# A change to a kernel

A Trainium2 kernel in raw Bass. Each change is traced through the code before it is run; then its result is given, and at the end why.

## The inputs

The reference program's inputs, by name, type and shape:

~~~text
x: float32 [6250, 96]
src: int32 [206250]
dst: int32 [206250]
edge_attr_32: float32 [206250, 32]
L0_gnn_W1_msg: float32 [96, 96]
L0_gnn_W1_edge: float32 [32, 96]
L0_gnn_W1_root: float32 [96, 96]
L0_gnn_b1: float32 [96]
L0_gnn_W2_msg: float32 [96, 96]
L0_gnn_W2_edge: float32 [32, 96]
L0_gnn_W2_root: float32 [96, 96]
L0_gnn_b2: float32 [96]
L1_gnn_W_self1: float32 [96, 96]
L1_gnn_W_neigh1: float32 [96, 96]
L1_gnn_b1: float32 [96]
L1_gnn_W_self2: float32 [96, 96]
L1_gnn_W_neigh2: float32 [96, 96]
L1_gnn_b2: float32 [96]
~~~

## The kernel

This version passes the check below. Parts that the changes do not touch are left out, as marked.

~~~python
import concourse.bass as bass
from concourse import mybir
from contextlib import ExitStack
N = 6250
D = 96
DA = 32
E = 206250
P = 128
CHUNK = P
CPG = 4
GROUP = CPG * CHUNK
GPI = 4
TURN = GPI * GROUP
TURNS = -(-E // TURN)
EP = TURNS * TURN
CHUNKS = EP // CHUNK
GROUPS = EP // GROUP
B = 10
H = B // 2
NT = -(-N // (B * P)) * B
NTURNS = NT // B
HALVES = NT // H
FULL = N // P
REST = N - FULL * P
HI = FULL + 1
PADN = NT * P - 1
ZROW = EP
BIG = 3.3895313892515355e38
EPS = 1e-5
CONVS = 4
MAXC = (0, 1)
WIN = 8
WCH = 4
WIN_CAP = WCH * CHUNK
KEYS = HI * WIN
WB = 7
NWIN = -(-N // WIN)
KB = GPI
KB_STEP = WB - KB
# ... lines 40 to 45 stand in the diff
               w_msg1, w_edge1, w_root1, b1, w_msg2, w_edge2, w_root2, b2,
               s_self1, s_neigh1, sb1, s_self2, s_neigh2, sb2, out):
    fp32 = mybir.dt.float32
    bf16 = mybir.dt.bfloat16
    fp16 = mybir.dt.float16
    i32 = mybir.dt.int32
# ... lines 52 to 54 left out
    ds = bass.ds
    table = nc.dram_tensor("table", (NT * P, D), fp32, kind="Internal").ap()
    scanned_rows = nc.dram_tensor("scanned_rows", (EP + 7, D), fp32, kind="Internal").ap()
    masks = nc.dram_tensor("masks", (2, EP), bf16, kind="Internal").ap()
    slabs = nc.dram_tensor("slabs", (NT, P, HI * P), bf16, kind="Internal").ap()
    ctx = ExitStack()
    with ctx:
        def sb(name, shape, dt=fp32, scope=ctx):
            return scope.enter_context(nc.sbuf_tensor(name, shape, dt))
        def sem(name):
            return ctx.enter_context(nc.semaphore(name))
        ident = sb("ident", [P, P])
# ... lines 67 to 70 left out
        epsc = sb("epsc", [P, 1])
        win_node = sb("win_node", [P, WB], i32)
        win_node_f = sb("win_node_f", [P, WB])
# ... lines 74 to 80 stand in the diff
        deg = sb("deg", [P, NT])
        inv_deg = sb("inv_deg", [P, NT])
        end_row = sb("end_row", [P, NT], i32)
        end_idx = sb("end_idx", [P, B], i32)
# ... lines 85 to 91 stand in the diff
        mv = sb("mv", [P, 2, H, 2])
        std = sb("std", [P, 2, H])
        rstd = sb("rstd", [P, 2, H])
        shift = sb("shift", [P, 2, H])
        featT = sb("featT", [D + 1, 2, H * P])
        msg = sb("msg", [P, B, D])
        row_i = row_first[:, :].bitcast(i32)
# ... lines 99 to 103 left out
        early = ExitStack()
        with early:
            bad = sb("bad", [P, 2], scope=early)
            bad_w = sb("bad_w", [P, WB], scope=early)
# ... lines 108 to 114 stand in the diff
            with lists:
                dst_i = sb("dst_i", [P, CHUNKS], i32, lists)
                line = sb("line", [P, CHUNKS], i32, lists)
# ... lines 118 to 128 stand in the diff
        with sparse:
            idx = sb("idx", [P, GPI, CPG], i32, sparse)
            rows = sb("rows", [P, GPI, CPG, D], scope=sparse)
            attr = sb("attr", [P, GROUP], scope=sparse)
            mask = sb("mask", [D, GPI, GROUP], bf16, sparse)
            scan = sb("scan", [D, GPI, GROUP], scope=sparse)
            back = sb("back", [P, GPI, CPG * D], scope=sparse)
            hot_lo = sb("hot_lo", [P, GPI * CPG, P], bf16, sparse)
# ... lines 137 to 145 stand in the diff
        ps_back = [psum[:, j, :] for j in (2, 3)]
        ps_win = [psum[:, j, :] for j in (4, 5)]
        ps_deg = psum[:, 6, :]
        ps_cum = psum[:, 7, :]
        ps_turned = [psum[:, j:j + 2, :].rearrange("p a b -> p (a b)") for j in (0, 4)]
        ps_m = [psum[:, j, :] for j in (2, 3)]
        ps_r = [psum[:, j, :] for j in (6, 7)]
        weights_in = sem("weights_in")
        edges_in = sem("edges_in")
        nodes_in = sem("nodes_in")
        zeroed = sem("zeroed")
        masks_made = sem("masks_made")
        masks_stored = sem("masks_stored")
        pool_const = sem("pool_const")
        dve_step = sem("dve_step")
        pool_passed = sem("pool_passed")
        rows_in = sem("rows_in")
        dve_passed = sem("dve_passed")
        act_passed = sem("act_passed")
# ... lines 165 to 170 left out
        rows_known = sem("rows_known")
# ... lines 172 to 182 left out
        slab_stored = sem("slab_stored")
# ... lines 184 to 193 left out
        agg_in = [sem(f"agg_in{h}") for h in range(2)]
        feats_made = sem("feats_made")
        feats_turned = sem("feats_turned")
# ... lines 197 to 203 stand in the diff
        norm_made = sem("norm_made")
        resid_made = sem("resid_made")
        part2_made = sem("part2_made")
        parts_made = sem("parts_made")
        agg_used = sem("agg_used")
        nexts_in = sem("nexts_in")
        lines_in = sem("lines_in")
        slab_in = [sem(f"slab_in{j}") for j in range(SLABS)]
        dense_made = sem("dense_made")
        dense_used = sem("dense_used")
# ... lines 214 to 220 stand in the diff
            return i * GPI + (c * GROUPS + g)
        def win_no(i, c, w):
            return i * GPI + (c * CSLABS * 4 * GPI + w)
        @block.sync
        def _(sp):
            def store_table(c):
                with sp.Fori(0, NTURNS) as i:
                    for h in range(2):
                        sp.wait_ge(prods_taken, half_no(i, c, h) + 3)
                        sp.dma_start(
                            table[ds(i * (B * P) + h * H * P, H * P), :].rearrange("(t p) d -> p t d", p=P),
                            msg[:, h * H:(h + 1) * H, :]).then_inc(table_stored[h], 16)
            def edge_loads(c):
                with sp.Fori(0, TURNS) as i:
                    for g in range(GPI):
                        if g == 0 and c in MAXC:
                            sp.wait_ge(msgs_made, group_no(i, c, GPI))
                            sp.dma_start(attr[:, :], attr_t[ds(i * P, P), :]).then_inc(attr_in, 16)
# ... lines 239 to 276 stand in the diff
            edge_loads(1)
            sp.wait_ge(ok_known, 1)
# ... lines 279 to 287 stand in the diff
                    edge_loads(c)
        @block.gpsimd
        def _(pool):
            def gather_edges(c):
                pool.wait_ge(table_stored[0], 16 * NTURNS * (c + 1) + 16)
                pool.wait_ge(table_stored[1], 16 * NTURNS * (c + 1) + 16)
# ... lines 294 to 325 left out
            def split_messages():
                with pool.Fori(0, NTURNS) as i:
                    for h in range(2):
# ... lines 329 to 331 left out
                        pool.wait_ge(prods_taken, half_no(i, 3, h) + 3)
                        pool.sem_inc(pool_passed, 1)
                        pool.tensor_tensor(m, m, part[0], ALU.subtract).then_inc(resid_made, 1)
                        pool.wait_ge(resid_made, n + (NTURNS + 1))
                        pool.wait_ge(part2_made, n + (NTURNS + 1))
                        pool.sem_inc(pool_passed, 1)
                        pool.tensor_tensor(part[2], m, part[1], ALU.subtract).then_inc(parts_made, 1)
# ... lines 339 to 345 stand in the diff
            pool.memset(zrow[:, :], 0.0)
            pool.memset(w_edge[0][:, :, :], 0.0)
            pool.memset(w_edge[1][:, :, :], 0.0)
# ... lines 349 to 351 left out
            pool.memset(ident[:, :], 0.0).then_inc(pool_const, 1)
            pool.wait_ge(pool_const, 1)
            pool.affine_select(out=ident[:, :], in_=ident[:, :], compare_op=ALU.not_equal, fill=1.0,
                               base=0, pattern=[[-1, P]], channel_multiplier=1)
# ... lines 356 to 362 stand in the diff
            gather_keys(1)
            gather_ends(0)
            pool.wait_ge(rows_known, 2)
            pool.affine_select(out=bad_w[:, :], in_=bad_w[:, :], compare_op=ALU.is_ge, fill=0.0,
                               base=NWIN - 1, pattern=[[-P, WB]], channel_multiplier=-1).then_inc(rows_known, 1)
# ... lines 368 to 376 left out
                    gather_ends(c)
        @block.scalar
        def _(act):
# ... lines 380 to 388 stand in the diff
                th = ds(i * B + h * H, H)
                m = ps_m[h][:, 0:H * D].rearrange("p (t d) -> p t d", d=D)
                slot = msg[:, h * H:(h + 1) * H, :]
                act.wait_ge(prods_made, n + 3)
                if form == "stored":
                    act.wait_ge(table_stored[h], (i + p * NTURNS) * 16 + 16)
                    nc.scalar.copy(slot, m).then_inc(prods_taken, 1)
                if form == "kept":
                    act.sem_inc(act_passed, 1)
                    nc.scalar.copy(kept[:, th, :], m)
                    nc.scalar.copy(hparts[0][:, th, 0:D], m).then_inc(prods_taken, 1)
                if form == "split":
                    act.wait_ge(parts_made, half_no(i, 0, h) + (NTURNS - 1))
# ... lines 402 to 412 stand in the diff
            def normalize(i, p, h):
                act.wait_ge(norm_made, half_no(i, p // 2, h) + 1)
                act.wait_ge(feats_turned, half_no(i, p, h) + 1)
# ... lines 416 to 422 stand in the diff
                def step(turned, normed, taken):
                    if normed and p in (0, 2):
                        deviation(normed[0], p, normed[1])
                    copy_turned(turned[0], p, turned[1], ps_turned[turned[1]])
                    if normed and p in (0, 2):
                        normalize(normed[0], p, normed[1])
                    if taken:
                        copy_products(taken[0], p, taken[1], form)
                if p in (0, 2):
                    deviation(0, p, 0)
                    normalize(0, p, 0)
                step((0, 0), (0, 1), None)
                with act.Fori(0, NTURNS - 1) as i:
                    step((i, 1), (i + 1, 0), (i, 0))
                    step((i + 1, 0), (i + 1, 1), (i, 1))
                step((NTURNS - 1, 1), None, (NTURNS - 1, 0))
                copy_products(NTURNS - 1, p, 1, form)
            def split_kept():
                with act.Fori(0, NTURNS) as i:
# ... lines 442 to 452 stand in the diff
                        act.wait_ge(out_made, i * 2 + (h + 1))
                        act.dma_start(out[ds(i * (B * P) + h * H * P, H * P), :].rearrange("(t p) d -> p t d", p=P),
                                      xs[:, ds(i * B + h * H, H), :]).then_inc(out_stored, 16)
                last = (NTURNS - 1) * B
                act.wait_ge(out_made, HALVES - 1)
                act.dma_start(out[last * P:(last + H) * P, :].rearrange("(t p) d -> p t d", p=P),
                              xs[:, last:last + H, :]).then_inc(out_stored, 16)
                act.wait_ge(out_made, HALVES)
# ... lines 461 to 493 left out
            def edge_loop_slabs(c):
                edge_turn(0, c, with_keys=True)
                with act.Fori(0, CSLABS) as j:
# ... lines 497 to 499 left out
                    act.dma_start(slabs[ds(j + c * CSLABS, 1), :, :].rearrange("a p n -> p (a n)"),
                                  new_slab[:, :, :].rearrange("p k d -> p (k d)")).then_inc(slab_stored, 16)
            def copy_keys(c, b):
                act.wait_ge(keys_turned, c * KB + b + 1)
                for o, bank in ((keyT, 0), (loT, 1)):
                    last = nc.scalar.copy(
                        o[:, b * P * WCH:(b + 1) * P * WCH].rearrange("p (w r) -> p r w", r=WCH),
                        ps_win[bank].rearrange("p (r w) -> p r w", r=WCH))
                last.then_inc(keys_copied, 1)
# ... lines 509 to 528 stand in the diff
        def _(pe):
            def turn_half(i, p, h, banks, lag):
                n = half_no(i, p, h)
# ... lines 532 to 591 stand in the diff
                    bank = ps_msg[g % 2][0:D, :]
                    pe.wait_ge(scan_done, n + 3)
                    if c in MAXC:
# ... lines 595 to 598 left out
                    for k in range(CPG):
                        o = bank[:, k * CHUNK:(k + 1) * CHUNK]
                        if c in MAXC:
                            last = nc.tensor.matmul(o, rows[:, g, k, :], ident[:, :], start=False, stop=k == CPG - 1)
                        else:
                            last = nc.tensor.transpose(o, rows[:, g, k, :], ident[:, :])
                    last.then_inc(msgs_made, 1)
                def scan_out(g):
# ... lines 607 to 609 left out
                    for k in range(CPG):
                        last = nc.tensor.transpose(ps_back[g % 2][:, k * D:(k + 1) * D],
# ... lines 612 to 647 left out
            def turn_keys(c, b):
# ... lines 649 to 652 left out
                for bank, k in ((0, k_key), (1, k_lo)):
                    for r in range(WCH):
                        last = nc.tensor.transpose(ps_win[bank][:, r * P:(r + 1) * P], k[:, r, :], ident[:, :])
                last.then_inc(keys_turned, 1)
            pe.sem_inc(msgs_made, GPI)
# ... lines 658 to 670 stand in the diff
            pe.wait_ge(deg_copied, 1)
            nc.tensor.matmul(ps_cum[:, 0:NT], tri[:, :], deg[:, :], start=True, stop=True)
# ... lines 673 to 679 stand in the diff
            ok = pe.value_load(ok_i[0:1, 0:1])
# ... lines 681 to 688 stand in the diff
            with pe.Else():
                for c in (2, 3):
                    node_pass(c)
                    edge_loop(c)
        @block.vector
        def _(dve):
            steps = [0]
            def link(ins):
                ins.then_inc(dve_step, 1)
                steps[0] += 1
                dve.wait_ge(dve_step, steps[0])
            def bcast(v):
                return v.rearrange("p (t a) -> p t a", a=1).to_broadcast([P, H, D])
            def turns(per):
                base = steps[0]
                with dve.Fori(0, NTURNS) as i:
                    seen = [0]
                    def hop(ins):
                        ins.then_inc(dve_step, 1)
                        seen[0] += 1
                        dve.wait_ge(dve_step, i * (2 * per) + (base + seen[0]))
                    yield i, hop
                    assert seen[0] == 2 * per, seen[0]
                steps[0] = base + 2 * per * NTURNS
# ... lines 713 to 718 left out
            def sums(i, p, h, hop, dense):
                hb = slice(h * H, (h + 1) * H)
                th = ds(i * B + h * H, H)
                dve.wait_ge(roots_made, half_no(i, p, h) - (HALVES - 3))
                if dense:
                    add_parts(i, p, h)
                    dve.wait_ge(dense_used, i * B + ((p - 3) * NT + h * H + H + 2))
                else:
                    dve.wait_ge(agg_in[h], (i + (p - 1) * NTURNS + 1) * (16 * H))
                if p in (3, 4):
                    hop(nc.vector.tensor_tensor(cent[:, :, :], agg[:, hb, :], bcast(inv_deg[:, th]), ALU.mult))
                    hop(nc.vector.tensor_tensor(tmp[:, :, :], cent[:, :, :], root[:, th, :], ALU.add))
                else:
                    hop(nc.vector.tensor_tensor(tmp[:, :, :], agg[:, hb, :], root[:, th, :], ALU.add))
                if not dense:
                    dve.sem_inc(agg_used, 1)
            def norm(i, p, h, hop):
                k = half_no(i, p // 2, h)
                dve.sem_inc(dve_passed, 1)
                for s in range(H):
                    last = nc.vector.bn_stats(stats[:, s, :], xs[:, ds(i * B + (h * H + s), 1), :].rearrange("p t d -> p (t d)"))
                hop(last)
                dve.sem_inc(dve_passed, 1)
                for s in range(H):
                    last = nc.vector.bn_aggr(mv[:, h, s, :], stats[:, s, :])
                last.then_inc(var_made, 1)
                dve.wait_ge(std_made, k + 1)
                hop(nc.vector.reciprocal(rstd[:, h, :], std[:, h, :]))
# ... lines 747 to 759 stand in the diff
                            nc.vector.scalar_tensor_tensor(f, tmp[:, :, :], 0.01, tmp[:, :, :], ALU.mult, ALU.max).then_inc(feats_made, 1)
                        if p == 3:
                            nc.vector.tensor_scalar(f, tmp[:, :, :], 0.0, None, ALU.max).then_inc(feats_made, 1)
                        if p in (1, 3):
                            dve.wait_ge(feats_made, half_no(i, p, h) + 1)
# ... lines 765 to 771 stand in the diff
            def split_kept():
                part = [hparts[0][:, :, j * D:(j + 1) * D] for j in range(PARTS)]
                with dve.Fori(0, NTURNS) as i:
                    t = ds(i * B, B)
                    dve.wait_ge(prods_taken, half_no(i, 2, 1) + 3)
                    nc.vector.tensor_tensor(kept[:, t, :], kept[:, t, :], part[0][:, t, :], ALU.subtract).then_inc(resid_made, 1)
# ... lines 778 to 782 left out
            def edge_turn(i, c, quarter=None, with_keys=False):
                if c == 0:
# ... lines 785 to 790 left out
                    nc.vector.tensor_tensor(
# ... lines 792 to 794 left out
                        ALU.is_equal).then_inc(hot_made, 1)
                for g in range(GPI):
                    n = group_no(i, c, g)
                    if quarter is not None:
                        v = i - 1
                        dve.wait_ge(wins_made, win_no(v, c, g) + 1)
                        for r in range(WCH):
# ... lines 802 to 808 stand in the diff
                    dve.wait_ge(msgs_made, n + GPI + 1)
                    dve.wait_ge(back_made, n + 1)
                    dve.wait_ge(scan_done, n + GPI)
                    nc.vector.tensor_tensor_scan(
                        scan[:, g, :], mask[:, g, :], ps_msg[g % 2][0:D, :], scan[:, (g - 1) % GPI, GROUP - 1:GROUP],
                        ALU.add if c in MAXC else ALU.mult,
                        ALU.max if c in MAXC else ALU.add).then_inc(scan_done, 1)
# ... lines 816 to 822 left out
            def edge_loop_slabs(c):
                edge_turn(0, c, with_keys=True)
                with dve.Fori(0, CSLABS) as j:
                    for quarter in range(4):
# ... lines 827 to 849 stand in the diff
            dve.sem_inc(agg_used, 2)
            dve.sem_inc(back_copied, 2)
            dve.sem_inc(prods_taken, 2)
# ... lines 853 to 878 stand in the diff
            nc.vector.tensor_copy(hi_b[:, :], prev[:, :])
            link(nc.vector.tensor_scalar(line[:, :], dst_i[:, :], P - 1, None, ALU.bitwise_and))
            link(nc.vector.tensor_copy(lo_b[:, :], line[:, :]))
# ... lines 882 to 965 left out
~~~

## The check

Each version is built for the chip and then run in the instruction-level simulator with its race detector on. The run must end, and the outputs must be finite and agree with the reference within bounds. A version can fail by a data race, a semaphore race, a deadlock, NaN or inf, wrong values, a read of memory that it has not written, or a refusal by the build. The simulator fills memory that was never written with NaN and refuses most reads of bytes that still belong to an earlier tile. The race detector takes semaphore waits and drains, with what follows from them, as order. Queue order serves between TensorE's matmuls and transposes, except in the row-tile case below; on another engine it does not order a compute instruction's write after an earlier compute instruction's read, whatever the distance. It also counts as data races, when nothing orders them, two engines on one PSUM bank and 32-partition quadrant, reads included; two matmuls from different row tiles of one tiling mode into one bank and quadrant; and two Pool instructions in which different Q7 cores both read or both write the same 16 partitions, the cores being counted from each operand's start partition. A wait on an engine's compute instruction covers its earlier compute instructions. Most reads of SBUF or PSUM bytes last written under another tensor's name are refused, padding included.

## Change 1, to the kernel above

~~~diff
--- before.py
+++ after.py
@@ -40,6 +40,7 @@
 CSLABS = NT // 2
 DEG_CAP = 256
 SLABS = 5
+FREE_SLABS = 3
 PARTS = 3
 EROWS = CHUNKS + WCH
 def gnn_kernel(nc: bass.Bass, x, src_t, dst_t, dst_line, edges_packed, attr_t,
@@ -74,7 +75,7 @@
         row_first = sb("row_first", [P, CHUNKS])
         w_cat = [sb(f"w_cat{c}", [D + 1, 2 * D]) for c in range(CONVS)]
         w_edge = [sb(f"w_edge{c}", [P, GPI, D]) for c in MAXC]
-        iota_k = sb("iota_k", [P, KEYS], fp16)
+        iota_k = sb("iota_k", [P, KEYS + 1], fp16)
         src_i = sb("src_i", [P, CHUNKS + GPI * CPG], i32)
         xs = sb("xs", [P, NT, D])
         root = sb("root", [P, NT, D])
@@ -85,7 +86,7 @@
         row_at = sb("row_at", [P, 2, WB])
         row_idx = sb("row_idx", [P, WB, WCH], i32)
         agg = sb("agg", [P, B, D])
-        feat = sb("feat", [P, B, D])
+        feat = sb("feat", [P, B, D + 1])
         tmp = sb("tmp", [P, H, D])
         cent = sb("cent", [P, H, D])
         stats = sb("stats", [P, H, 6])
@@ -108,7 +109,7 @@
             bad_d = sb("bad_d", [P, HI], scope=early)
             krow = sb("krow", [P, KB, WCH, 2 * CHUNK], i32, early)
             k_loc = sb("k_loc", [P, WCH, CHUNK], i32, early)
-            k_a = sb("k_a", [P, WCH, CHUNK], i32, early)
+            k_s = sb("k_s", [P, WCH, CHUNK], i32, early)
             k_key = sb("k_key", [P, WCH, CHUNK], scope=early)
             k_lo = sb("k_lo", [P, WCH, CHUNK], scope=early)
             lists = ExitStack()
@@ -118,11 +119,11 @@
                 prev = sb("prev", [P, CHUNKS], i32, lists)
                 hi_b = sb("hi_b", [P, CHUNKS], bf16, lists)
                 lo_b = sb("lo_b", [P, CHUNKS], bf16, lists)
-                mask_max = sb("mask_max", [P, CHUNKS], bf16, lists)
-                mask_sum = sb("mask_sum", [P, CHUNKS], bf16, lists)
-                iota_i = k_loc[:, :, :].rearrange("p r e -> p (r e)")[:, 0:KEYS]
+                row_flag = sb("row_flag", [P, CHUNKS], scope=lists)
+                mask_max = row_flag[:, :].bitcast(bf16)[:, 0:CHUNKS]
+                mask_sum = row_flag[:, :].bitcast(bf16)[:, CHUNKS:2 * CHUNKS]
+                iota_i = k_loc[:, :, :].rearrange("p r e -> p (r e)")[:, 0:KEYS + 1]
                 iota_b = sb("iota_b", [P, P], bf16, lists)
-                row_flag = prev[:, :].bitcast(fp32)
         hparts = [sb(f"hparts{j}", [P, NT, PARTS * D], bf16) for j in range(2)]
         kept = hparts[1][:, :, :].bitcast(fp32)[:, :, 0:D]
         sparse = ExitStack()
@@ -137,9 +138,12 @@
             hot_hi = sb("hot_hi", [P, GPI * CPG, NT], bf16, sparse)
             win_lo = sb("win_lo", [P, 2, WCH, P], bf16, sparse)
             win_key = sb("win_key", [P, 2, WCH, KEYS], bf16, sparse)
-            new_slab = sb("new_slab", [P, HI, P], bf16, sparse)
-            keyT = sb("keyT", [P, KB * P * WCH], scope=sparse)
-            loT = sb("loT", [P, KB * P * WCH], scope=sparse)
+            windows = ExitStack()
+            with windows:
+                new_slab = sb("new_slab", [P, HI, P], bf16, windows)
+                keyT = sb("keyT", [P, KB * P * WCH], scope=windows)
+                loT = sb("loT", [P, KB * P * WCH], scope=windows)
+            featT_all = sb("featT_all", [D + 1, NT, P], scope=sparse)
         slab = sb("slab", [P, SLABS, HI, P], bf16)
         psum = ctx.enter_context(nc.psum_tensor("psum", [P, 8, GROUP], fp32))
         ps_msg = [psum[:, j, :] for j in (0, 1)]
@@ -197,7 +201,9 @@
         featT_copied = sem("featT_copied")
         prods_made = sem("prods_made")
         prods_taken = sem("prods_taken")
+        root_prods_made = sem("root_prods_made")
         roots_made = sem("roots_made")
+        first_weights_in = sem("first_weights_in")
         table_stored = [sem(f"table_stored{h}") for h in range(2)]
         var_made = sem("var_made")
         std_made = sem("std_made")
@@ -214,7 +220,7 @@
         out_made = sem("out_made")
         out_stored = sem("out_stored")
         block = ctx.enter_context(nc.Block())
-        W_DMAS = 3 * CONVS + GPI * len(MAXC)
+        W_DMAS = 3 * (CONVS - 1) + GPI * len(MAXC)
         def half_no(i, p, h):
             return i * 2 + (p * HALVES + h)
         def group_no(i, c, g):
@@ -239,38 +245,38 @@
                         sp.wait_ge(scan_done, group_no(i, c, g + 1))
                         m = masks[0 if c in MAXC else 1, ds(i * TURN + g * GROUP, GROUP)]
                         sp.dma_start(mask[:, g, :], m.rearrange("(a e) -> a e", a=1).to_broadcast([D, GROUP])).then_inc(mask_in[g], 16)
-            def slab_loads(c):
-                with sp.Fori(0, NTURNS) as i:
-                    for s in range(B):
-                        t = i * B + ((c - 2) * NT + s)
-                        sp.wait_ge(dense_made, t + 1)
-                        sp.dma_start(slab[:, s % SLABS].rearrange("p k d -> p (k d)"),
-                                     slabs[ds(i * B + s, 1), :, :].rearrange("a p n -> p (a n)")).then_inc(slab_in[s % SLABS], 16)
+            def slab_load(i, c, s):
+                t = i * B + ((c - 2) * NT + s)
+                sp.wait_ge(dense_made, t + 1)
+                sp.dma_start(slab[:, s % SLABS].rearrange("p k d -> p (k d)"),
+                             slabs[ds(i * B + s, 1), :, :].rearrange("a p n -> p (a n)")).then_inc(slab_in[s % SLABS], 16)
+            def weight_loads(c, wm, wr, b, landed):
+                sp.dma_start(w_cat[c][0:D, 0:D], wm).then_inc(landed, 16)
+                sp.dma_start(w_cat[c][0:D, D:2 * D], wr).then_inc(landed, 16)
+                sp.dma_start(w_cat[c][D:D + 1, D:2 * D], b.rearrange("(a d) -> a d", a=1)).then_inc(landed, 16)
             sp.wait_ge(zeroed, 1)
-            sp.dma_start(row_i, dst_t[0:1, :].to_broadcast([P, CHUNKS])).then_inc(rows_in, 16)
             sp.dma_start(xs[:, 0:FULL, :], x[0:FULL * P, :].rearrange("(t p) d -> p t d", p=P)).then_inc(nodes_in, 16)
             sp.dma_start(xs[0:REST, FULL, :], x[FULL * P:N, :]).then_inc(nodes_in, 16)
-            for c, (wm, wr, b) in enumerate([(w_msg1, w_root1, b1), (w_msg2, w_root2, b2),
-                                             (s_neigh1, s_self1, sb1), (s_neigh2, s_self2, sb2)]):
-                sp.dma_start(w_cat[c][0:D, 0:D], wm).then_inc(weights_in, 16)
-                sp.dma_start(w_cat[c][0:D, D:2 * D], wr).then_inc(weights_in, 16)
-                sp.dma_start(w_cat[c][D:D + 1, D:2 * D], b.rearrange("(a d) -> a d", a=1)).then_inc(weights_in, 16)
+            sp.dma_start(row_i, dst_t[0:1, :].to_broadcast([P, CHUNKS])).then_inc(rows_in, 16)
+            weight_loads(0, w_msg1, w_root1, b1, first_weights_in)
+            sp.dma_start(src_i[:, 0:CHUNKS], src_t).then_inc(edges_in, 16)
+            sp.dma_start(line[:, :], dst_line[1:1 + EP].rearrange("(p c) -> p c", p=P)).then_inc(lines_in, 16)
+            sp.dma_start(prev[:, :], dst_line[0:EP].rearrange("(p c) -> p c", p=P)).then_inc(lines_in, 16)
+            sp.dma_start(dst_i[:, :], dst_t).then_inc(edges_in, 16)
+            for c, (wm, wr, b) in enumerate([(w_msg2, w_root2, b2), (s_neigh1, s_self1, sb1), (s_neigh2, s_self2, sb2)]):
+                weight_loads(c + 1, wm, wr, b, weights_in)
             for c, we in enumerate([w_edge1, w_edge2]):
                 for g in range(GPI):
                     sp.dma_start(w_edge[c][DA * g:DA * g + DA, g, :], we).then_inc(weights_in, 16)
             for j, stored in enumerate(back_stored + table_stored + [slab_stored]):
                 sp.dma_start(scanned_rows[ZROW + j:ZROW + j + 1, :], zrow[0:1, :]).then_inc(stored, 16)
-            sp.dma_start(src_i[:, 0:CHUNKS], src_t).then_inc(edges_in, 16)
-            sp.dma_start(dst_i[:, :], dst_t).then_inc(edges_in, 16)
+            store_table(0)
+            sp.wait_ge(masks_made, 1)
+            sp.dma_start(masks[0, :].rearrange("(p c) -> p c", p=P), mask_max).then_inc(masks_stored, 16)
+            sp.dma_start(masks[1, :].rearrange("(p c) -> p c", p=P), mask_sum).then_inc(masks_stored, 16)
             sp.wait_ge(rows_known, 1)
-            sp.dma_start(line[:, :], dst_line[1:1 + EP].rearrange("(p c) -> p c", p=P)).then_inc(lines_in, 16)
-            sp.dma_start(prev[:, :], dst_line[0:EP].rearrange("(p c) -> p c", p=P)).then_inc(lines_in, 16)
             sp.dma_start(row_at[0:P - 1, 1, :], row_at[1:P, 0, :]).then_inc(nexts_in, 16)
             sp.dma_start(row_at[P - 1:P, 1, 0:WB - 1], row_at[0:1, 0, 1:WB]).then_inc(nexts_in, 16)
-            store_table(0)
-            sp.wait_ge(masks_made, 1)
-            sp.dma_start(masks[0, :].rearrange("(p c) -> p c", p=P), mask_max[:, :]).then_inc(masks_stored, 16)
-            sp.dma_start(masks[1, :].rearrange("(p c) -> p c", p=P), mask_sum[:, :]).then_inc(masks_stored, 16)
             sp.wait_ge(masks_stored, 32)
             edge_loads(0)
             store_table(1)
@@ -279,9 +285,16 @@
             ok = sp.value_load(ok_i[0:1, 0:1])
             with sp.If(ok):
                 sp.wait_ge(slab_stored, 16 * (NT + 1))
-                sp.wait_ge(feats_made, 2 * HALVES + 1)
-                slab_loads(2)
-                slab_loads(3)
+                sp.wait_ge(feats_made, 3 * HALVES - 2)
+                for s in range(FREE_SLABS):
+                    slab_load(0, 2, s)
+                sp.wait_ge(roots_made, 3 * HALVES + 2)
+                for s in range(FREE_SLABS, B):
+                    slab_load(0, 2, s)
+                for c, begin in ((2, 1), (3, 0)):
+                    with sp.Fori(begin, NTURNS) as i:
+                        for s in range(B):
+                            slab_load(i, c, s)
             with sp.Else():
                 for c in (2, 3):
                     store_table(c)
@@ -339,7 +352,7 @@
             pool.memset(xs[:, FULL:NT, :], 0.0)
             for c in range(CONVS):
                 pool.memset(w_cat[c][:, :], 0.0)
-            pool.memset(featT[:, :, :], 1.0)
+            pool.memset(feat[:, :, :], 1.0)
             pool.memset(row_at[:, :, :], 0.0)
             pool.memset(epsc[:, :], EPS)
             pool.memset(src_i[:, CHUNKS:], 0)
@@ -356,7 +369,7 @@
             pool.affine_select(out=tri[:, :], in_=ones[:, :], compare_op=ALU.is_ge, fill=0.0,
                                base=0, pattern=[[1, P]], channel_multiplier=-1)
             pool.iota(win_node[:, :], pattern=[[P * WIN, WB]], base=0, channel_multiplier=WIN)
-            pool.iota(iota_i, pattern=[[1, KEYS]], base=0, channel_multiplier=0).then_inc(pool_const, 1)
+            pool.iota(iota_i, pattern=[[1, KEYS + 1]], base=0, channel_multiplier=0).then_inc(pool_const, 1)
             pool.wait_ge(rows_known, 1)
             gather_keys(0)
             gather_edges(0)
@@ -380,9 +393,18 @@
             def copy_turned(i, p, h, banks):
                 n = half_no(i, p, h)
                 act.wait_ge(feats_turned, n + 3)
-                act.wait_ge(prods_made, n + 1)
+                act.sem_inc(act_passed, 1)
+                t = i * B + h * H
+                nc.scalar.copy(featT_all[:, ds(t, H - 1), :],
+                               banks[0:D + 1, 0:GROUP].rearrange("p (t n) -> p t n", n=P))
+                nc.scalar.copy(featT_all[:, ds(t + (H - 1), 1), :],
+                               banks[0:D + 1, GROUP:H * P].rearrange("p (t n) -> p t n", n=P)).then_inc(featT_copied, 1)
+            def copy_turned_dense(i, p, h, banks):
+                n = half_no(i, p, h)
+                act.wait_ge(feats_turned, n + 3)
+                act.wait_ge(root_prods_made, n + 1)
                 for o in (slice(0, GROUP), slice(GROUP, H * P)):
-                    last = nc.scalar.copy(featT[0:D, h, o], banks[0:D, o])
+                    last = nc.scalar.copy(featT[:, h, o], banks[0:D + 1, o])
                 last.then_inc(featT_copied, 1)
             def copy_products(i, p, h, form):
                 n = half_no(i, p, h)
@@ -402,11 +424,15 @@
                     act.sem_inc(act_passed, 1)
                     nc.scalar.copy(hparts[1][:, th, 0:D], m)
                     nc.scalar.copy(slot, m).then_inc(prods_taken, 1)
-                nc.scalar.copy(root[:, th, :], ps_r[h][:, 0:H * D].rearrange("p (t d) -> p t d", d=D)).then_inc(roots_made, 1)
-                if form == "split":
-                    act.wait_ge(resid_made, half_no(i, 0, h) + (NTURNS + 1))
-                    act.sem_inc(act_passed, 1)
-                    nc.scalar.copy(hparts[1][:, th, D:2 * D], slot).then_inc(part2_made, 1)
+            def copy_root(i, p, h):
+                act.wait_ge(root_prods_made, half_no(i, p, h) + 3)
+                act.sem_inc(act_passed, 1)
+                nc.scalar.copy(root[:, ds(i * B + h * H, H), :],
+                               ps_r[h][:, 0:H * D].rearrange("p (t d) -> p t d", d=D)).then_inc(roots_made, 1)
+            def copy_roots(p):
+                with act.Fori(0, NTURNS) as i:
+                    for h in range(2):
+                        copy_root(i, p, h)
             def deviation(i, p, h):
                 act.wait_ge(var_made, half_no(i, p // 2, h) + 1)
                 nc.scalar.activation(std[:, h, :], mv[:, h, :, 1], ACT.Sqrt, bias=epsc[:, 0:1]).then_inc(std_made, 1)
@@ -416,7 +442,7 @@
                 act.sem_inc(act_passed, 1)
                 for s in range(H):
                     last = nc.scalar.activation(
-                        feat[:, h * H + s, :], xs[:, ds(i * B + (h * H + s), 1), :].rearrange("p t d -> p (t d)"),
+                        feat[:, h * H + s, 0:D], xs[:, ds(i * B + (h * H + s), 1), :].rearrange("p t d -> p (t d)"),
                         ACT.Relu, bias=shift[:, h, s:s + 1], scale=rstd[:, h, s:s + 1])
                 last.then_inc(feats_made, 1)
             def node_pass(p, form):
@@ -442,11 +468,18 @@
                     act.wait_ge(resid_made, i + 1)
                     act.sem_inc(act_passed, 1)
                     nc.scalar.copy(hparts[0][:, ds(i * B, B), D:2 * D], kept[:, ds(i * B, B), :]).then_inc(part2_made, 1)
+                    for h in range(2):
+                        copy_root(i, 2, h)
             def dense_pass(p):
                 with act.Fori(0, NTURNS) as i:
                     for h in range(2):
-                        copy_turned(i, p, h, ps_turned[0])
+                        copy_turned_dense(i, p, h, ps_turned[0])
                         copy_products(i, p, h, "split")
+                        copy_root(i, p, h)
+                        act.wait_ge(resid_made, half_no(i, 0, h) + (NTURNS + 1))
+                        act.sem_inc(act_passed, 1)
+                        nc.scalar.copy(hparts[1][:, ds(i * B + h * H, H), D:2 * D],
+                                       msg[:, h * H:(h + 1) * H, :]).then_inc(part2_made, 1)
             def store_result():
                 with act.Fori(0, NTURNS - 1) as i:
                     for h in range(2):
@@ -509,20 +542,26 @@
             act.wait_ge(edges_in, 32)
             first_indices(0)
             node_pass(0, "stored")
+            copy_roots(0)
             edge_loop_slabs(0)
             first_indices(1)
+            act.wait_ge(slab_stored, (CSLABS + 1) * 16)
             node_pass(1, "stored")
+            copy_roots(1)
             edge_loop_slabs(1)
             act.wait_ge(ok_known, 1)
             ok = act.value_load(ok_i[0:1, 0:1])
             with act.If(ok):
+                act.wait_ge(slab_stored, (NT + 1) * 16)
                 node_pass(2, "kept")
                 split_kept()
                 dense_pass(3)
             with act.Else():
+                act.wait_ge(slab_stored, (NT + 1) * 16)
                 for c in (2, 3):
                     first_indices(c)
                     node_pass(c, "stored")
+                    copy_roots(c)
                     edge_loop(c)
             store_result()
         @block.tensor
@@ -532,60 +571,71 @@
                 pe.wait_ge(feats_made, n + 1)
                 pe.wait_ge(featT_copied, n + (3 - lag))
                 for s in range(H):
-                    last = nc.tensor.transpose(banks[0:D, s * P:(s + 1) * P], feat[:, h * H + s, :], ident[:, :])
+                    last = nc.tensor.transpose(banks[0:D + 1, s * P:(s + 1) * P], feat[:, h * H + s, :], ident[:, :])
                 last.then_inc(feats_turned, 1)
-            def multiply_half(i, p, h):
+            def multiply_half(i, p, h, turned, name, free, made):
                 n = half_no(i, p, h)
+                ps, w = (ps_m, w_cat[p][:, 0:D]) if name == "msg" else (ps_r, w_cat[p][:, D:2 * D])
                 pe.wait_ge(featT_copied, n + 3)
-                pe.wait_ge(prods_taken, n + 1)
-                pe.wait_ge(roots_made, n + 1)
+                pe.wait_ge(free, n + 1)
                 for s in range(H):
-                    nc.tensor.matmul(ps_m[h][:, s * D:(s + 1) * D], featT[:, h, s * P:(s + 1) * P], w_cat[p][:, 0:D],
-                                     start=True, stop=True)
-                    last = nc.tensor.matmul(ps_r[h][:, s * D:(s + 1) * D], featT[:, h, s * P:(s + 1) * P],
-                                            w_cat[p][:, D:2 * D], start=True, stop=True)
-                last.then_inc(prods_made, 1)
-            def dense_tile(i, q, s, first=False):
+                    last = nc.tensor.matmul(ps[h][:, s * D:(s + 1) * D], turned(i, h, s), w, start=True, stop=True)
+                last.then_inc(made, 1)
+            def messages_half(i, h, p, turned=None):
+                multiply_half(i, p, h, turned or in_all, "msg", prods_taken, prods_made)
+            def root_half(i, h, p, turned=None):
+                multiply_half(i, p, h, turned or in_all, "root", roots_made, root_prods_made)
+            def in_all(i, h, s):
+                return featT_all[:, i * B + h * H + s, :]
+            def in_ring(i, h, s):
+                return featT[:, h, s * P:(s + 1) * P]
+            def dense_tile(i, q, s, first=False, begin=0, end=HI):
                 t = i * B + (q * NT + s)
-                pe.wait_ge(slab_in[s % SLABS], (i * (B // SLABS) + (q * (NT // SLABS) + s // SLABS + 1)) * 16)
-                pe.wait_ge(dense_used, t + 1)
-                for k in range(HI):
+                if begin == 0:
+                    pe.wait_ge(slab_in[s % SLABS], (i * (B // SLABS) + (q * (NT // SLABS) + s // SLABS + 1)) * 16)
+                    pe.wait_ge(dense_used, t + 1)
+                for k in range(begin, end):
                     if first and q == 0 and k % B == 0:
                         pe.wait_ge(parts_made, k // B + 1)
-                    if first and q == 1 and k in (0, NT - H):
-                        pe.wait_ge(parts_made, NTURNS + HALVES - (k == 0))
+                    if first and q == 1 and k in (0, NT - B, NT - H):
+                        pe.wait_ge(parts_made, NTURNS + HALVES - {0: 2, NT - B: 1, NT - H: 0}[k])
                     last = nc.tensor.matmul(ps_win[s % 2][:, 0:PARTS * D], slab[:, s % SLABS, k, :],
                                             hparts[q][:, k, :], start=k == 0, stop=k == HI - 1)
-                last.then_inc(dense_made, 1)
+                if end == HI:
+                    last.then_inc(dense_made, 1)
             def node_pass(p):
                 def turn(i, h):
                     turn_half(i, p, h, ps_turned[h], 2)
+                halves = [(i, h) for i in range(NTURNS) for h in range(2)]
                 turn(0, 0)
-                with pe.Fori(0, NTURNS - 1) as i:
-                    turn(i, 1)
-                    multiply_half(i, p, 0)
-                    turn(i + 1, 0)
-                    multiply_half(i, p, 1)
-                turn(NTURNS - 1, 1)
-                for h in range(2):
-                    multiply_half(NTURNS - 1, p, h)
-            def dense_half(i, q, h, first=False):
-                for s in range(h * H, (h + 1) * H):
-                    dense_tile(i, q, s, first and s == 0)
+                for behind, half in zip(halves, halves[1:]):
+                    turn(*half)
+                    messages_half(*behind, p)
+                messages_half(*halves[-1], p)
+                for half in halves:
+                    root_half(*half, p)
+                pe.wait_ge(roots_made, (p + 1) * HALVES + 2)
+            def dense_half(i, q, h, begin=0):
+                for s in range(h * H + begin, (h + 1) * H):
+                    dense_tile(i, q, s)
             def dense_pass(p):
                 q = p - 3
                 def node_half(i, h):
                     turn_half(i, p, h, ps_turned[0], 1)
-                    multiply_half(i, p, h)
-                dense_half(0, q, 0, True)
+                    messages_half(i, h, p, in_ring)
+                    root_half(i, h, p, in_ring)
+                dense_tile(0, q, 0, True)
+                dense_half(0, q, 0, 1)
                 with pe.Fori(0, NTURNS - 1) as i:
                     dense_half(i, q, 1)
                     node_half(i, 0)
                     dense_half(i + 1, q, 0)
                     node_half(i, 1)
                 dense_half(NTURNS - 1, q, 1)
-                for h in range(2):
-                    node_half(NTURNS - 1, h)
+                node_half(NTURNS - 1, 0)
+                dense_tile(0, q + 1, 0, True, 0, NT - B)
+                node_half(NTURNS - 1, 1)
+                dense_tile(0, q + 1, 0, True, NT - B, HI)
             def edge_turn(i, c, quarter=None, with_keys=False):
                 def gather_in(g):
                     n = group_no(i, c, g)
@@ -658,13 +708,14 @@
             pe.sem_inc(back_made, GPI)
             pe.sem_inc(feats_turned, 2)
             pe.sem_inc(prods_made, 2)
+            pe.sem_inc(root_prods_made, 2)
             pe.sem_inc(hot_used, 1)
             pe.sem_inc(wins_made, 2)
             pe.sem_inc(dense_made, SLABS)
-            pe.wait_ge(weights_in, 16 * W_DMAS)
+            pe.wait_ge(first_weights_in, 16 * 3)
             pe.wait_ge(pool_const, 2)
             node_pass(0)
-            pe.wait_ge(roots_made, HALVES + 2)
+            pe.wait_ge(weights_in, 16 * W_DMAS)
             nc.tensor.matmul(ps_deg[:, 0:NT], zbf[:, :], zbf[:, 0:NT], start=True, stop=False)
             edge_loop_slabs(0)
             nc.tensor.matmul(ps_deg[:, 0:NT], zbf[:, :], zbf[:, 0:NT], start=False, stop=True).then_inc(deg_made, 1)
@@ -673,7 +724,6 @@
             nc.tensor.matmul(ps_cum[:, NT:2 * NT], ones[:, :], deg[:, :], start=True, stop=True).then_inc(cum_made, 1)
             node_pass(1)
             pe.wait_ge(bad_made, 1)
-            pe.wait_ge(roots_made, 2 * HALVES + 2)
             nc.tensor.matmul(ps_cum[0:1, 0:1], ones[:, 0:1], bad[:, 0:1], start=True, stop=True).then_inc(bad_summed, 1)
             edge_loop_slabs(1)
             pe.wait_ge(ok_known, 1)
@@ -681,8 +731,8 @@
             with pe.If(ok):
                 node_pass(2)
                 dense_pass(3)
-                for h in range(2):
-                    dense_half(0, 1, h, True)
+                dense_half(0, 1, 0, 1)
+                dense_half(0, 1, 1)
                 with pe.Fori(1, NTURNS) as i:
                     for h in range(2):
                         dense_half(i, 1, h)
@@ -747,13 +797,12 @@
                 nc.vector.scalar_tensor_tensor(shift[:, h, :], mv[:, h, :, 0], -1.0, rstd[:, h, :],
                                                ALU.mult, ALU.mult).then_inc(norm_made, 1)
             def node_pass(p, dense):
-                for i, hop in turns({0: 2, 1: 1, 2: 5, 3: 2, 4: 2}[p]):
+                for i, hop in turns({1: 1, 2: 5, 3: 2, 4: 2}[p]):
                     for h in range(2):
                         th = ds(i * B + h * H, H)
-                        f = feat[:, h * H:(h + 1) * H, :]
+                        f = feat[:, h * H:(h + 1) * H, 0:D]
                         xt = xs[:, th, :]
-                        if p > 0:
-                            sums(i, p, h, hop, dense)
+                        sums(i, p, h, hop, dense)
                         if p in (1, 3):
                             dve.wait_ge(feats_turned, half_no(i, p, h) + 1)
                         if p == 1:
@@ -765,7 +814,6 @@
                         if p == 2:
                             hop(nc.vector.scalar_tensor_tensor(tmp[:, :, :], tmp[:, :, :], 0.01, tmp[:, :, :], ALU.mult, ALU.max))
                             hop(nc.vector.tensor_tensor(xt, xt, tmp[:, :, :], ALU.add))
-                        if p in (0, 2):
                             norm(i, p, h, hop)
                         if p == 4:
                             nc.vector.tensor_tensor(xt, xt, tmp[:, :, :], ALU.add).then_inc(out_made, 1)
@@ -802,7 +850,7 @@
                             col = v * (GPI * WCH) + (g * WCH + r + c * (CSLABS * 4 * GPI - KB_STEP * P) * WCH)
                             nc.vector.tensor_scalar(win_lo[:, g % 2, r, :], iota_k[:, 0:P], loT[:, ds(col, 1)],
                                                     None, ALU.is_equal)
-                            last = nc.vector.tensor_scalar(win_key[:, g % 2, r, :], iota_k[:, :],
+                            last = nc.vector.tensor_scalar(win_key[:, g % 2, r, :], iota_k[:, 1:],
                                                            keyT[:, ds(col, 1)], None, ALU.is_equal)
                         last.then_inc(wins_hot, 1)
                     dve.wait_ge(mask_in[g], (i + c * TURNS + 1) * 16)
@@ -827,23 +875,19 @@
                         edge_turn(j * 4 + (quarter + 1), c, quarter)
             def keys(c, b):
                 u = c * KB + b
-                w = c * KB_STEP + b
                 s_part, d_part = krow[:, b, :, 0:CHUNK], krow[:, b, :, CHUNK:2 * CHUNK]
+                first = win_node[:, c * KB_STEP + b:c * KB_STEP + b + 1]
                 dve.wait_ge(krow_in[b], 16 * WCH * (c + 1))
                 if u >= 1:
                     dve.wait_ge(keys_turned, u)
-                link(nc.vector.tensor_tensor(k_loc[:, :, :], d_part,
-                                             win_node[:, w:w + 1].rearrange("p (a c) -> p a c", a=1).to_broadcast([P, WCH, CHUNK]),
-                                             ALU.subtract))
-                link(nc.vector.tensor_scalar(k_a[:, :, :], k_loc[:, :, :], -WIN, None, ALU.bitwise_and))
-                link(nc.vector.tensor_scalar(k_lo[:, :, :], k_a[:, :, :], 0.0, None, ALU.is_equal))
-                link(nc.vector.tensor_scalar(k_a[:, :, :], s_part, 7, 3, ALU.logical_shift_right, ALU.logical_shift_left))
-                link(nc.vector.tensor_tensor(k_key[:, :, :], k_a[:, :, :], k_loc[:, :, :], ALU.add))
-                link(nc.vector.scalar_tensor_tensor(k_key[:, :, :], k_key[:, :, :], 1.0, k_lo[:, :, :], ALU.add, ALU.mult))
-                link(nc.vector.tensor_scalar(k_key[:, :, :], k_key[:, :, :], -1.0, None, ALU.add))
-                link(nc.vector.tensor_scalar(k_a[:, :, :], s_part, P - 1, None, ALU.bitwise_and))
+                nc.vector.tensor_tensor(k_loc[:, :, :], d_part,
+                                        first.rearrange("p (a c) -> p a c", a=1).to_broadcast([P, WCH, CHUNK]), ALU.subtract)
+                link(nc.vector.tensor_scalar(k_s[:, :, :], s_part, 7, 3, ALU.logical_shift_right, ALU.logical_shift_left))
+                link(nc.vector.scalar_tensor_tensor(k_key[:, :, :], k_s[:, :, :], 1.0, k_loc[:, :, :], ALU.add, ALU.add))
+                link(nc.vector.tensor_scalar(k_loc[:, :, :], k_loc[:, :, :], -WIN, None, ALU.bitwise_and))
+                nc.vector.scalar_tensor_tensor(k_key[:, :, :], k_loc[:, :, :], 0.0, k_key[:, :, :], ALU.is_equal, ALU.mult)
+                link(nc.vector.scalar_tensor_tensor(k_lo[:, :, :], k_s[:, :, :], -float(P // WIN), s_part, ALU.mult, ALU.add))
                 dve.sem_inc(krow_used, 1)
-                link(nc.vector.tensor_copy(k_lo[:, :, :], k_a[:, :, :]))
                 dve.sem_inc(keys_made, 1)
             dve.sem_inc(scan_done, GPI)
             dve.sem_inc(featT_copied, 2)
@@ -853,26 +897,29 @@
             dve.sem_inc(roots_made, 2)
             dve.sem_inc(wins_copied, 2)
             dve.sem_inc(dense_used, 2)
-            dve.wait_ge(rows_in, 16)
+            dve.wait_ge(nodes_in, 32)
             dve.wait_ge(pool_const, 2)
             link(nc.vector.tensor_copy(win_node_f[:, :], win_node[:, :]))
-            link(nc.vector.tensor_copy(row_flag, row_i))
-            link(nc.vector.tensor_copy(row_first[:, :], row_flag))
-            for b in range(WB):
-                link(nc.vector.tensor_scalar(row_flag, row_first[:, :], win_node_f[:, b:b + 1], 0.0, ALU.is_lt, ALU.add,
-                                             accum_out=row_at[:, 0, b:b + 1]))
-            link(nc.vector.tensor_scalar(row_at[:, 0, :], row_at[:, 0, :], -1.0, 0.0, ALU.add, ALU.max))
-            for r in range(WCH):
-                link(nc.vector.tensor_scalar(row_idx[:, :, r], row_at[:, 0, :], float(r), None, ALU.add))
-            dve.sem_inc(rows_known, 1)
-            dve.wait_ge(nodes_in, 32)
-            dve.wait_ge(weights_in, 16 * W_DMAS)
-            dve.wait_ge(pool_const, 2)
-            node_pass(0, False)
+            for t in range(NTURNS):
+                for h in range(2):
+                    norm(t, 0, h, link)
+                    b = 2 * t + h - 1
+                    if b == 0:
+                        dve.wait_ge(rows_in, 16)
+                        link(nc.vector.tensor_copy(row_flag[:, :], row_i))
+                        link(nc.vector.tensor_copy(row_first[:, :], row_flag[:, :]))
+                    if 0 <= b < WB:
+                        link(nc.vector.tensor_scalar(row_flag[:, :], row_first[:, :], win_node_f[:, b:b + 1], 0.0, ALU.is_lt, ALU.add,
+                                                     accum_out=row_at[:, 0, b:b + 1]))
+                    if b == WB:
+                        link(nc.vector.tensor_scalar(row_at[:, 0, :], row_at[:, 0, :], -1.0, 0.0, ALU.add, ALU.max))
+                        for r in range(WCH):
+                            link(nc.vector.tensor_scalar(row_idx[:, :, r], row_at[:, 0, :], float(r), None, ALU.add))
+                        dve.sem_inc(rows_known, 1)
             dve.wait_ge(lines_in, 32)
             link(nc.vector.tensor_tensor(line[:, :].bitcast(fp32), line[:, :], prev[:, :], ALU.not_equal))
-            nc.vector.tensor_scalar(mask_max[:, :], line[:, :].bitcast(fp32), -BIG, None, ALU.mult)
-            nc.vector.tensor_scalar(mask_sum[:, :], line[:, :].bitcast(fp32), -1.0, 1.0, ALU.mult, ALU.add).then_inc(masks_made, 1)
+            nc.vector.tensor_scalar(mask_max, line[:, :].bitcast(fp32), -BIG, None, ALU.mult)
+            nc.vector.tensor_scalar(mask_sum, line[:, :].bitcast(fp32), -1.0, 1.0, ALU.mult, ALU.add).then_inc(masks_made, 1)
             dve.wait_ge(masks_made, 1)
             dve.wait_ge(edges_in, 32)
             link(nc.vector.tensor_scalar(prev[:, :], dst_i[:, :], 7, None, ALU.logical_shift_right))
~~~

### Trace

1. The diff in order. New FREE_SLABS=3. iota_k and iota_i grow to KEYS+1=393. feat gains column D. k_a becomes k_s. row_flag is its own tensor and the masks are views of it. keyT, loT and new_slab sit in scope windows, with featT_all over them. New semaphores root_prods_made and first_weights_in; W_DMAS=17. SP loads are reordered and the first turn's slab loads split 3+7. Pool memsets feat instead of featT. ACT copies 97 rows and copies roots separately. PE splits message and root products, unrolls node_pass, and cuts tile 0 of q=1 in two. DVE has new key arithmetic and an unrolled pass 0.

2. Numbers: NT=50, NTURNS=5, HALVES=10, HI=49, KEYS=392, CHUNKS=1616, CSLABS=25.

3. Space. Sparse before the windows: 64+6144+2048+4096+8192+6144+4096+1600+2048+6272=40704 bytes. Windows: 12544+8192+8192=28928; featT_all: 50*128*4=25600. The peak stays 69632. The lists keep their size, since row_flag's 6464 bytes replace two of 3232. Permanent printed tensors come to about 82 KB, hparts to 57600, so about 209.5 KB against about 208 KiB (the Trainium skill's SBUF page: 224 KiB less 16 KiB). Some allocations are left out, but growth is 40 bytes in feat and 2 in iota_k. No refusal appears.

4. Does slab loading overwrite featT_all? slab starts at the sparse base. Slots 0-2 cover 0..37632, below 40704. Slot 3 enters featT_all, and SP first does `sp.wait_ge(roots_made, 3 * HALVES + 2)`, that is 32: two initial plus all 30 root copies, each after its PE products. The early slots wait for `feats_made` 28, later than the old 21, and pass 2 feats depend on pass 1's edge results. Both closed by those waits.

5. Does featT_all collide with keyT, loT and new_slab? Pass 0: copy_roots(0) waits root_prods_made up to 9+3=12, so every PE read has ended before edge_loop_slabs(0) on ACT. Before pass 1 ACT waits slab_stored 26*16: the zero row plus 25 slab stores. New_slab's last windows came through wins_made, behind DVE's reads of keyT and loT by wins_hot. Before pass 2, 51*16 in both branches. All 50 tiles are rewritten per pass before `pe.wait_ge(featT_copied, n + 3)`, so no read falls under another name. Calls of copy_keys are in left-out lines, but ACT's main body has none outside the edge loops.

6. Is the bias row right? Pool memsets feat to 1.0 before ident's pool_const; PE and DVE wait pool_const 2, and ACT's first write follows var_made. Later writers touch only 0:D. The transpose gives 97 partitions, reaching quadrant 3 of banks 0,1 or 4,5. Bank order rests on feats_turned n+3 and featT_copied n+1 (n+2 in the dense pass), which cover every quadrant. The message weight's row D is zero by memset. Featured copies are [97,4,128] and [97,1,128], matching 512 and 128 columns.

7. Product semaphores. root_prods_made starts at 2 from PE; copy_root waits n+3; root_half waits roots_made n+1, so half n-2 has left banks 6 or 7. Messages use prods_taken n+1 in banks 2,3. Pass 0: PE does ten messages, then ten roots; ACT does ten products, then copy_roots. No cycle. node_pass ends at roots_made (p+1)*10+2, which replaces the two removed waits before ps_deg and ps_cum and, since ACT copies products first, also frees banks 2,3 for ps_back.

8. Pass 2 roots are copied in split_kept: ACT waits resid_made i+1, made by DVE after prods_taken only. PE stalls at most on roots_made, which ACT advances. Can root be overwritten before DVE reads it? DVE's sums for a half precede its feats_made, then PE, then copy_root. Ordered.

9. Dense pass: copy_turned_dense waits root_prods_made n+1; for n=30 that is 31 against 32 present; the root products follow the messages, so featT's slot is free. ACT then products, root, resid_made. Pool needs only prods_taken. No circular wait.

10. Split tile (q=1, s=0). Part one, k=0..39, waits parts_made 15-2=13: five kept turns plus halves 0..7, exactly k below 40. Part two waits 14 at k=40 and 15 at k=45. slab_in[0] must be 176, the eleventh load, gated by dense_made 51, which is 46 tiles; all 50 of q=0 are issued. dense_used 51 needs tile 48, consumed by DVE before half 9's feats. node_half(4,1) between uses banks 0,1,3,7, so bank 4's accumulation keeps its bits. dense_made rises only at end==HI; the caller resumes at tile 1.

11. Keys. k_loc is written without link, but the next link's wait covers it. k_key = k_s+1+k_loc, then k_loc is masked in place after that read is waited for, then multiplied by equality with zero: 1..392 or 0, matched to iota_k[:, 1:]. k_lo = s-16*((s>>7)<<3) = s mod 128. Values stay below 2^24, so fp32 is exact. The last link also covers k_key before keys_made, and krow_used follows the last s_part read. iota_k's filling is left out; iota_i fits 393 of 512.

12. DVE pass 0. b=2t+h-1 runs -1..8: seven counts at 0..6, row_idx and rows_known at 7 (t=4,h=0). Each instruction is linked, so steps and turns' base agree. stats reuse waits std_made; rstd's rewrite follows deviation, behind the earlier normalize. Per-turn hops for p=2: 1+2+2=5, unchanged.

13. Does the SP reorder stall? store_table(0) waits prods_taken; that needs norms, first_weights_in and edges_in 32, all issued earlier. Pool posts pool_const 2 before rows_known. masks_made follows DVE pass 0 and lines_in. prev is no longer row_flag, so its early load is safe. The mask views are written after row_flag's linked uses. weights_in counts 9+8=17, and PE waits before w_edge.

14. Weighing: nothing certain or likely was met. The riskiest new access is slab slot 3 over featT_all, closed by `sp.wait_ge(roots_made, 3 * HALVES + 2)`. Left-out lines keep some doubt. The forecast is that the version passes.

Verdict before the run: it passes the check (chance of passing: 83 in 100).

### Result

The version passed the check.

## Why change 1 passed

A near version failed with a data race:

~~~text
RaceCondition: Single-core race (core 0)
READ(idx) without proper synchronization with prior op WRITE(row_flag) which is DVE instruction #138, but this READ is only synchronized with DVE instructions through #135.
Prior Instruction I-8680 : DVE TensorScalarPtr out=[dt.bfloat16@row_flag_set+1616:[[3232, 128], [1, 1616]]] in=[dt.float32@line_set:[[1616, 128], [1, 1616]], -1, 1] op0=AluOpType.mult reverse0=False op1=AluOpType.add reverse1=False apply_transpose=False is_tensor_scalar_addr=False is_scalar_tensor_tensor=False is_tensor_tensor_scan=False negate_second_output=False  update:S[masks_made]++1
[cut]
~~~

From that version to this one:

~~~diff
--- before.py
+++ after.py
@@ -110,7 +110,6 @@
             krow = sb("krow", [P, KB, WCH, 2 * CHUNK], i32, early)
             k_loc = sb("k_loc", [P, WCH, CHUNK], i32, early)
-            k_a = sb("k_a", [P, WCH, CHUNK], i32, early)
+            k_s = sb("k_s", [P, WCH, CHUNK], i32, early)
             k_key = sb("k_key", [P, WCH, CHUNK], scope=early)
-            k_s = sb("k_s", [P, WCH, CHUNK], i32, early)
             k_lo = sb("k_lo", [P, WCH, CHUNK], scope=early)
             lists = ExitStack()
@@ -885,7 +884,7 @@
                                         first.rearrange("p (a c) -> p a c", a=1).to_broadcast([P, WCH, CHUNK]), ALU.subtract)
                 link(nc.vector.tensor_scalar(k_s[:, :, :], s_part, 7, 3, ALU.logical_shift_right, ALU.logical_shift_left))
-                link(nc.vector.tensor_scalar(k_a[:, :, :], k_loc[:, :, :], -WIN, None, ALU.bitwise_and))
                 link(nc.vector.scalar_tensor_tensor(k_key[:, :, :], k_s[:, :, :], 1.0, k_loc[:, :, :], ALU.add, ALU.add))
-                nc.vector.scalar_tensor_tensor(k_key[:, :, :], k_a[:, :, :], 0.0, k_key[:, :, :], ALU.is_equal, ALU.mult)
+                link(nc.vector.tensor_scalar(k_loc[:, :, :], k_loc[:, :, :], -WIN, None, ALU.bitwise_and))
+                nc.vector.scalar_tensor_tensor(k_key[:, :, :], k_loc[:, :, :], 0.0, k_key[:, :, :], ALU.is_equal, ALU.mult)
                 link(nc.vector.scalar_tensor_tensor(k_lo[:, :, :], k_s[:, :, :], -float(P // WIN), s_part, ALU.mult, ALU.add))
                 dve.sem_inc(krow_used, 1)
~~~

The tightest place is the memory shared in time by `early`/`lists` and `hparts`. Unpadded per partition, `bad`, `bad_w`, `bad_d` take 232 bytes, `krow` 16384, the four k-tensors 8192 and the lists 32576: 57384. `hparts` takes 2·50·288·2 = 57600 in the same place, with `sparse`, `idx` first, above it. So, unpadded, the lists end 216 bytes below `idx`.

The near version kept `k_a` beside `k_s`: 2048 bytes more, 59432. Unpadded, its `row_flag` spans 52712 to 59176, and `mask_sum` (offset 1616 bf16, 3232 bytes, as in the message) covers 55944 to 59176, hence `idx` at 57600 to 57664. The message names that pair: DVE #138 writes `mask_sum`, and the read of `idx` is synchronized only through #135. Which instruction reads `idx` is in left-out lines; likely the gather. The addresses are computed, assuming scope-order placement.

In the passing version `k_s` replaces `k_a`, and `k_loc` is masked in place by `link(nc.vector.tensor_scalar(k_loc[:, :, :], k_loc[:, :, :], -WIN, None, ALU.bitwise_and))`, placed after the linked read of `k_loc`. The kernel before had the same 57384 bytes. Rule, from the message: a write and a later read of the same bytes need an order, whatever the tensor names.

On a chip. No chip run of this version is shown, and a pass in the simulator leaves that open.

The trace in hindsight. The forecast was right, though the tightest margin was not examined: step 3 notes "The lists keep their size" for the SBUF total, never comparing `early` and `lists` with `hparts`. Two statements in step 12 are false. "Each instruction is linked": in `norm`, `bn_aggr` increments `var_made` and `shift` increments `norm_made`, and only the last `bn_stats` is linked; the step count still agrees. "Per-turn hops for p=2: 1+2+2=5": that is per half; a turn has 10, as `assert seen[0] == 2 * per` asks. Step 9's "Pool needs only prods_taken" is incomplete: in `split_messages` Pool also waits for `part2_made` before it raises `parts_made`, but ACT raises `part2_made` right after its wait on `resid_made`, so there is still no cycle. Step 3's "about 82 KB" is somewhat high: the printed permanent tensors recount to 80542 bytes unpadded, and the total to 207774, which leaves its conclusion unchanged. The in-place mask order in step 11 holds. The pass settles the doubts over `copy_keys` (step 5) and the filling of `iota_k` (step 11), which rested on left-out lines, for the simulator only.

To carry over. When a change adds or drops a scratch tensor in a scope whose bytes are reused later, add up that scope against the tensors placed over it, and check which live tensor begins just above its end.
